# A change to a kernel

A Trainium2 kernel in Tile for eight cores. Each change is traced through the code before it is run; then its result is given, and at the end why.

## The inputs

From the reference program:

~~~python
kernel_name = 'mk_xattn_ffn_d1_seqx_r2_aa3513'
~~~

The reference program's inputs, by name, type and shape, before any split over the cores:

~~~text
x: bfloat16 [8, 512, 512]
ctx_1024: bfloat16 [8, 77, 512]
L0_xattn_Wq: bfloat16 [512, 512]
L0_xattn_bq: bfloat16 [512]
L0_xattn_Wk: bfloat16 [512, 512]
L0_xattn_bk: bfloat16 [512]
L0_xattn_Wv: bfloat16 [512, 512]
L0_xattn_bv: bfloat16 [512]
L0_xattn_Wo: bfloat16 [512, 512]
L0_xattn_bo: bfloat16 [512]
L0_ffn_ln1_weight: bfloat16 [512]
L0_ffn_ln1_bias: bfloat16 [512]
L0_ffn_ln2_weight: bfloat16 [512]
L0_ffn_ln2_bias: bfloat16 [512]
L0_ffn_qkv_weight: bfloat16 [768, 512]
L0_ffn_proj_weight: bfloat16 [512, 512]
L0_ffn_router_weight: bfloat16 [512, 8]
L0_ffn_moe_w1: bfloat16 [8, 512, 1024]
L0_ffn_moe_w2: bfloat16 [8, 1024, 512]
~~~

## The kernel

This version passes the check below.

~~~python
import concourse.bass as bass
from concourse import mybir
from concourse.masks import make_identity
AF = mybir.ActivationFunctionType
OP = mybir.AluOpType
F32 = mybir.dt.float32
BF = mybir.dt.bfloat16
I32 = mybir.dt.int32
U32 = mybir.dt.uint32
ET = mybir.EngineType
AX = mybir.AxisListType
GROUP = [list(range(8))]
EPS = 1e-5
CAP = 1280.0
NEG = -1.0e30
SCALE = 1.0 / (32.0 ** 0.5)
HALF = 256
def input_shard_spec():
    return {}
def kernel(tc, ins, outs):
    nc = tc.nc
    out = outs[0]
    V, S, G, PE = nc.vector, nc.scalar, nc.gpsimd, nc.tensor
    x_rows = ins["x"].rearrange("s (q r) d -> (s q) r d", r=32)
    ctx_rows = ins["ctx_1024"].rearrange("s k d -> (s k) d")
    pid = nc.partition_id()
    with (
        tc.sbuf_pool(name="const", bufs=1) as cp,
        tc.sbuf_pool(name="wts", bufs=1) as wp,
        tc.sbuf_pool(name="keep", bufs=1) as kp,
        tc.psum_pool(name="ps", bufs=1) as pp,
    ):
        nbank = [0]
        def bank(dtype=F32, n=512, i=None):
            if i is None:
                nbank[0] = (nbank[0] + 1) % 8
                i = nbank[0]
            return pp.tile([128, n], dtype, name=f"b{i}")
        ident = cp.tile([128, 128], BF, name="ident")
        make_identity(nc, ident[:])
        ones = cp.tile([128, 128], BF, name="ones")
        V.memset(ones[:], 1.0)
        tri = cp.tile([128, 128], BF, name="tri")
        V.memset(tri[:], 1.0)
        mhalf = cp.tile([128, 4], F32, name="mhalf")
        V.memset(mhalf[:], -0.5)
        mall = cp.tile([77, 8, 3, 4], BF, name="mall")
        V.memset(mall[:], 1.0)
        fall = cp.tile([128, 8, 8], F32, name="fall")
        V.memset(fall[:], 1.0)
        rows = kp.tile([24, 128], BF, name="rows")
        xt = kp.tile([128, 4, 512], BF, name="xt")
        resid = kp.tile([128, 4, 512], F32, name="resid")
        z = kp.tile([128, 4, 512], BF, name="z")
        vecs = kp.tile([128, 24], F32, name="vecs")
        rw = kp.tile([128, 4, 8], BF, name="rw")
        lg = kp.tile([128, 4, 8], F32, name="lg")
        def warm(n, i):
            b = bank(i=i)
            for _ in range(n):
                PE.matmul(b[:], ident[:], ones[:].unsqueeze(1).to_broadcast([128, 4, 128]), start=True, stop=True)
        with tc.sbuf_pool(name="A", bufs=1) as ap_, tc.manual_schedule(engines={ET.PE, ET.DVE, ET.Activation, ET.Pool, ET.SP}):
            a1_cm = tc.sbuf_pool(name="A1", bufs=1)
            a1 = a1_cm.__enter__()
            ctx = a1.tile([77, 512], BF, name="ctx")
            wk = a1.tile([128, 4, 512], BF, name="wA")
            wv = ap_.tile([128, 4, 512], BF, name="wB")
            wq = a1.tile([128, 4, 512], BF, name="wq")
            bvb = ap_.tile([128, 512], BF, name="bvb")
            bob = ap_.tile([128, 512], BF, name="bob")
            qkvr = a1.tile([128, 6, 512], BF, name="qkvr")
            def wview(n):
                return ins[n].rearrange("(k p) d -> p k d", p=128)
            qv = ins["L0_ffn_qkv_weight"].rearrange("(g c d) h -> g d c h", g=4, c=6, d=32)
            for i, n in enumerate(["L0_xattn_bq", "L0_xattn_bk", "L0_ffn_ln1_weight", "L0_ffn_ln1_bias", "L0_ffn_ln2_weight", "L0_ffn_ln2_bias"]):
                nc.scalar.dma_start(rows[4 * i : 4 * i + 4, :], ins[n].rearrange("(m p) -> m p", p=128))
            nc.scalar.dma_start(bvb[:], ins["L0_xattn_bv"][:].partition_broadcast(128))
            nc.scalar.dma_start(bob[:], ins["L0_xattn_bo"][:].partition_broadcast(128))
            nc.scalar.dma_start(rw[:], wview("L0_ffn_router_weight"))
            nc.sync.dma_start(wk[:], wview("L0_xattn_Wk"))
            nc.sync.dma_start(ctx[:], ins["ctx_1024"][bass.ds(pid, 1), :, :].rearrange("a k d -> (a k) d"))
            nc.sync.dma_start(xt[:], x_rows[:, bass.ds(pid * 4, 4), :])
            nc.sync.dma_start(wv[:], wview("L0_xattn_Wv"))
            nc.sync.dma_start(wq[:], wview("L0_xattn_Wq"))
            for g in range(4):
                nc.sync.dma_start(qkvr[32 * g : 32 * g + 32, :, :], qv[g])
            KW = 4 * 77
            kva = a1.tile([128, 8, KW + 528], BF, name="kva")
            cc_cm = tc.collective(replica_groups=GROUP, shared_outs=[kva[:]], sems=1)
            cc = cc_cm.__enter__()
            kvm = a1.tile([128, KW + 528], BF, name="kvm")
            vm = kvm[:, KW:].rearrange("p (h d) -> p h d", h=16)
            G.memset(kvm[:, KW:], 0.0)
            G.memset(vm[0:77, :, 32:33], 1.0)
            G.affine_select(mall[:], mall[:], pattern=[[4, 8], [32, 3], [1, 4]], compare_op=OP.is_ge, fill=0.0, base=0, channel_multiplier=-1)
            maskX = cp.tile([77, 12], BF, name="maskX")
            pid_p = G.partition_id()
            G.tensor_copy(maskX[:], mall[:, bass.ds(pid_p, 1), :, :].rearrange("p a b c -> p (a b c)"))
            warm(14, 7)
            bvec = bank(BF, 1024, i=0)
            PE.transpose(bvec[:, 0:24], rows[:], ident[0:24, 0:24])
            bq, bk = vecs[:, 0:4], vecs[:, 4:8]
            l1w, l1b, l2w, l2b = vecs[:, 8:12], vecs[:, 12:16], vecs[:, 16:20], vecs[:, 20:24]
            ctxT = a1.tile([128, 4, 77], BF, name="ctxT")
            b = bank(BF, 1024, i=1)
            for k in range(4):
                PE.transpose(b[:, k * 128 : k * 128 + 77], ctx[:, k * 128 : k * 128 + 128], ident[0:77, 0:77])
            S.copy(ctxT[:], b[:, 0:512].rearrange("p (k c) -> p k c", k=4)[:, :, 0:77])
            b = bank(i=2)
            for m in range(4):
                for k in range(4):
                    PE.matmul(b[:, m * 77 : m * 77 + 77], wk[:, k, m * 128 : m * 128 + 128], ctxT[:, k, :], start=(k == 0), stop=(k == 3))
            mva = ap_.tile([128, 4, 2], F32, name="mva")
            ra = ap_.tile([128, 4], F32, name="ra")
            def xstats(t):
                st = ap_.tile([128, 6], F32, name=f"sta{t}")
                V.bn_stats(st[:], xt[:, t, :])
                V.bn_aggr(mva[:, t, :], st[:])
                if t == 3:
                    V.tensor_scalar(ra[:], mva[:, :, 1], EPS, None, op0=OP.add)
                    G.tensor_tensor(ra[:], ra[:], mhalf[:], op=OP.pow)
            def xnorm(t):
                xn = a1.tile([128, 512], BF, name=f"xn{t % 2}")
                V.tensor_scalar(xn[:], xt[:, t, :], mva[:, t, 0:1], ra[:, t : t + 1], op0=OP.subtract, op1=OP.mult)
                return xn
            for t in range(4):
                xstats(t)
            V.tensor_copy(vecs[:], bvec[:, 0:24])
            V.tensor_tensor(
                kvm[:, 0:KW].rearrange("p (m c) -> p m c", m=4), b[:, 0:KW].rearrange("p (m c) -> p m c", m=4),
                bk.unsqueeze(2).to_broadcast([128, 4, 77]), op=OP.add,
            )
            b = bank(i=3)
            for k in range(4):
                PE.matmul(b[0:77, :], ctxT[:, k, :], wv[:, k, :], start=(k == 0), stop=(k == 3))
            xn0 = xnorm(0)
            V.tensor_tensor(
                vm[0:77, :, 0:32], b[0:77, :].rearrange("p (h d) -> p h d", h=16), bvb[0:77, :].rearrange("p (h d) -> p h d", h=16), op=OP.add,
            )
            inc = cc.remote_dma_broadcast_einops(kva[:], kvm[:], remote_sem=cc.sems[0], repeat="R p f -> S p R f")
            cc.wait_inc(cc.sems[0], inc, acquire=[kva[:]])
            cc_cm.__exit__(None, None, None)
            wo = ap_.tile([128, 4, 512], BF, name="wB")
            prr = a1.tile([128, 4, 512], BF, name="wA")
            V.tensor_copy(wo[0:1, 0, 0:1], kvm[0:1, KW : KW + 1])
            w1s, w2s = {}, {}
            nc.sync.dma_start(wo[:], wview("L0_xattn_Wo"))
            nc.sync.dma_start(prr[:], wview("L0_ffn_proj_weight"))
            def fetch(e):
                a = w1s[e] = wp.tile([128, 4, 1024], BF, name=f"w1{e % 6}")
                nc.sync.dma_start(a[:], ins["L0_ffn_moe_w1"][e].rearrange("(k p) f -> p k f", p=128))
                c = w2s[e] = wp.tile([128, 8, 512], BF, name=f"w2{e % 6}")
                nc.sync.dma_start(c[:], ins["L0_ffn_moe_w2"][e].rearrange("(k p) f -> p k f", p=128))
            for e in range(6):
                fetch(e)
            xnT = a1.tile([128, 4, 128, 4], BF, name="xnT")
            for t in range(4):
                xn = xn0 if t == 0 else xnorm(t)
                b = bank(BF, 1024, i=4 + t % 2)
                for k in range(4):
                    PE.transpose(b[:, k * 128 : k * 128 + 128], xn[:, k * 128 : k * 128 + 128], ident[:])
                (V.tensor_copy if t == 1 else S.copy)(xnT[:, :, :, t], b[:, 0:512].rearrange("p (k c) -> p k c", k=4))
            QT = a1.tile([128, 4, 512], BF, name="QT")
            for m in range(4):
                b = bank(i=m)
                for k in range(4):
                    PE.matmul(b[:], wq[:, k, m * 128 : m * 128 + 128], xnT[:, k, :, :].rearrange("p c t -> p (c t)"), start=(k == 0), stop=(k == 3))
                if m % 2:
                    V.tensor_scalar(QT[:, m, :], b[:], bq[:, m : m + 1], None, op0=OP.add)
                else:
                    S.activation(QT[:, m, :], b[:], AF.Identity, bias=bq[:, m : m + 1])
            x1 = ap_.tile([128, 4, 512], F32, name="x1")
            for t in range(4):
                G.tensor_tensor(x1[:, t, :], xt[:, t, :], bob[:], op=OP.add)
            WT = ap_.tile([128, 4, 6, 128], BF, name="WT")
            WTu = a1.tile([128, 4, 6, 128], BF, name="WTu")
            l1bc = ap_.tile([128, 4], BF, name="l1bc")
            V.tensor_copy(l1bc[:], l1b)
            for k in range(4):
                b = bank(BF, 1024, i=4 + k)
                for c in range(6):
                    PE.transpose(b[:, c * 128 : c * 128 + 128], qkvr[:, c, k * 128 : k * 128 + 128], ident[:])
                S.copy(WTu[:, k, :, :].rearrange("p c d -> p (c d)"), b[:, 0:768])
                V.tensor_scalar(WT[:, k, :, :].rearrange("p c d -> p (c d)"), b[:, 0:768], l1w[:, k : k + 1], None, op0=OP.mult)
            G.affine_select(tri[:], tri[:], pattern=[[1, 128]], compare_op=OP.is_gt, fill=0.0, base=0, channel_multiplier=-1)
            iota256 = cp.tile([128, HALF], BF, name="iota256")
            G.iota(iota256[:], pattern=[[1, HALF]], base=0, channel_multiplier=0, allow_small_or_imprecise_dtypes=True)
            iotaf = cp.tile([128, HALF], F32, name="iotaf")
            G.iota(iotaf[:], pattern=[[1, HALF]], base=0, channel_multiplier=0, allow_small_or_imprecise_dtypes=True)
            iota8 = cp.tile([128, 8], F32, name="iota8")
            G.iota(iota8[:], pattern=[[1, 8]], base=0, channel_multiplier=0, allow_small_or_imprecise_dtypes=True)
            pi = cp.tile([128, 1], I32, name="pi")
            G.iota(pi[:], pattern=[[0, 1]], base=0, channel_multiplier=1)
            cs = cp.tile([128, 8, 16], F32, name="cs")
            G.iota(cs[:], pattern=[[1, 8], [0, 16]], base=0, channel_multiplier=0, allow_small_or_imprecise_dtypes=True)
            cil = cp.tile([128, 8, 16], F32, name="cil")
            G.iota(cil[:], pattern=[[0, 8], [1, 16]], base=0, channel_multiplier=0, allow_small_or_imprecise_dtypes=True)
            G.affine_select(fall[:], fall[:], pattern=[[1, 8], [-1, 8]], compare_op=OP.is_gt, fill=0.0, base=0, channel_multiplier=0)
            less = cp.tile([128, 8], F32, name="less")
            G.tensor_copy(less[:], fall[:, bass.ds(pid_p, 1), :].rearrange("p a b -> p (a b)"))
            def masks():
                pil = cp.tile([128, 1], I32, name="pil")
                V.tensor_scalar(pil[:], pi[:], 15, None, op0=OP.bitwise_and)
                psi = cp.tile([128, 1], I32, name="psi")
                V.tensor_scalar(psi[:], pi[:], 4, None, op0=OP.arith_shift_right)
                V.tensor_copy(pf[:, 0:1], pil[:])
                V.tensor_copy(pf[:, 1:2], psi[:])
                V.tensor_copy(pf[:, 2:3], pi[:])
                V.tensor_scalar(cs[:], cs[:], pf[:, 1:2], None, op0=OP.is_ge)
                V.tensor_scalar(cil[:], cil[:], pf[:, 0:1], None, op0=OP.is_equal)
                V.tensor_tensor(cs[:], cs[:], cil[:], op=OP.mult)
                V.tensor_scalar(maskB[:], cs[:].rearrange("p a b -> p (a b)"), 1.0, -NEG, op0=OP.subtract, op1=OP.mult)
            pf = cp.tile([128, 3], F32, name="pf")
            maskB = cp.tile([128, 128], BF, name="maskB")
            aoT = ap_.tile([128, 4, 512], BF, name="aoT")
            rall = ap_.tile([128, 8, 16], F32, name="rall")
            def normalise(av, grp, ao):
                for q in range(2):
                    a3 = av[q][:, 0:264].rearrange("p (h d) -> p h d", h=8)
                    V.reciprocal(rall[:, grp, 8 * q : 8 * q + 8], a3[:, :, 32])
                for q in range(2):
                    a3 = av[q][:, 0:264].rearrange("p (h d) -> p h d", h=8)
                    V.tensor_tensor(
                        ao[:, 256 * q : 256 * q + 256].rearrange("p (h d) -> p h d", h=8), a3[:, :, 0:32],
                        rall[:, grp, 8 * q : 8 * q + 8].unsqueeze(2).to_broadcast([128, 8, 32]), op=OP.mult,
                    )
            def xscores(sp):
                pt = (a1.tile([128, 4, 512], BF, name="wq") if sp % 2 else a1.tile([128, 6, 512], BF, name="qkvr"))[0:77, 0:4, :]
                for jj in range(2):
                    bs = [bank(i=2 * jj), bank(i=2 * jj + 1)]
                    for u in range(2):
                        s = 2 * sp + u
                        for m in range(4):
                            c = (u * 4 + m) * 64
                            for j2 in range(2):
                                j = 2 * jj + j2
                                PE.matmul(
                                    bs[j2][0:77, c : c + 64],
                                    kva[32 * j : 32 * j + 32, s, m * 77 : m * 77 + 77],
                                    QT[32 * j : 32 * j + 32, m, s * 64 : s * 64 + 64],
                                    start=True, stop=True,
                                )
                    for j2 in range(2):
                        S.activation(pt[:, 2 * jj + j2, :], bs[j2][0:77, :], AF.Exp, scale=SCALE)
                    pm = pt[:, 2 * jj : 2 * jj + 2, :].rearrange("p j (u i) -> p (j u) i", u=8)[:, :, 0:12]
                    V.tensor_tensor(pm, pm, maskX[:].unsqueeze(1).to_broadcast([77, 16, 12]), op=OP.mult)
                return pt
            def xvalues(sp, pt):
                av = [bank(i=4), bank(i=5)]
                for h in range(16):
                    for u in range(2):
                        c = (u * 4 + h // 4) * 64
                        PE.matmul(
                            av[h // 8][64 * u : 64 * u + 64, (h % 8) * 33 : (h % 8) * 33 + 33],
                            pt[:, h % 4, c : c + 64],
                            kva[0:77, 2 * sp + u, KW + h * 33 : KW + h * 33 + 33],
                            start=True, stop=True, tile_position=(0, 64 * u),
                        )
                ao = a1.tile([128, 512], BF, name=f"ao{sp % 2}")
                normalise(av, sp, ao)
                return ao
            def xtrans(sp, ao):
                b = bank(BF, 1024, i=6)
                for m in range(4):
                    PE.transpose(b[:, m * 128 : m * 128 + 128], ao[:, m * 128 : m * 128 + 128], ident[:])
                V.tensor_copy(aoT[:, :, sp * 128 : sp * 128 + 128], b[:, 0:512].rearrange("p (m c) -> p m c", m=4))
            PT = ap_.tile([128, 4, 512], BF, name="PT")
            def ptrans(m):
                b = bank(BF, 1024, i=7)
                for o in range(4):
                    PE.transpose(b[:, o * 128 : o * 128 + 128], prr[:, o, m * 128 : m * 128 + 128], ident[:])
                V.tensor_copy(PT[:, m, :], b[:, 0:512])
            brow = ap_.tile([1, 768], BF, name="brow")
            l2bb = a1.tile([128, 4, 128], BF, name="l2bb")
            rwl = ap_.tile([128, 4, 8], BF, name="rwl")
            rwb = ap_.tile([128, 8], F32, name="rwb")
            def biases():
                for c0, n in [(0, 4), (4, 2)]:
                    b = bank(i=7)
                    for k in range(4):
                        PE.matmul(b[0:1, 0 : n * 128], l1bc[:, k : k + 1], WTu[:, k, c0 : c0 + n, :].rearrange("p c d -> p (c d)"), start=(k == 0), stop=(k == 3))
                    S.copy(brow[:, c0 * 128 : (c0 + n) * 128], b[0:1, 0 : n * 128])
                V.tensor_copy(l2bb[:], l2b.unsqueeze(2).to_broadcast([128, 4, 128]))
                V.tensor_tensor(rwl[:], rw[:], l2w.unsqueeze(2).to_broadcast([128, 4, 8]), op=OP.mult)
                b = bank(i=7)
                for k in range(4):
                    PE.matmul(b[:, 0:8], l2bb[:, k, :], rw[:, k, :], start=(k == 0), stop=(k == 3))
                V.tensor_copy(rwb[:], b[:, 0:8])
            p0 = xscores(0)
            biases()
            p1 = xscores(1)
            o0 = xvalues(0, p0)
            ptrans(0)
            p2 = xscores(2)
            o1 = xvalues(1, p1)
            xtrans(0, o0)
            ptrans(1)
            p3 = xscores(3)
            o2 = xvalues(2, p2)
            xtrans(1, o1)
            ptrans(2)
            o3 = xvalues(3, p3)
            xtrans(2, o2)
            ptrans(3)
            warm(3, 7)
            xtrans(3, o3)
            masks()
            a1_cm.__exit__(None, None, None)
            a2_cm = tc.sbuf_pool(name="A2", bufs=1, reuse_waits="tile")
            a2 = a2_cm.__enter__()
            hid = ap_.tile([128, 4, 512], F32, name="hid")
            h1 = hid
            mvb = ap_.tile([128, 4, 2], F32, name="mvb")
            rb = ap_.tile([128, 4, 2], F32, name="rb")
            nmr = ap_.tile([128, 4], F32, name="nmr")
            mvc = ap_.tile([128, 4, 2], F32, name="mvc")
            rc = ap_.tile([128, 4], F32, name="rc")
            VS = a2.tile([128, 4, 4, 33], BF, name="VS")
            V.memset(VS[:, :, :, 32:33], 1.0)
            sv = [{} for _ in range(4)]
            def wo_mm(t):
                b = sv[t]["wo"] = bank(i=[0, 2, 3, 0][t])
                for k in range(4):
                    PE.matmul(b[:], aoT[:, k, bass.ds(t, 128, step=4)], wo[:, k, :], start=(k == 0), stop=(k == 3))
            def wo_post(t):
                V.tensor_tensor(x1[:, t, :], sv[t]["wo"][:], x1[:, t, :], op=OP.add)
                st = ap_.tile([128, 6], F32, name=f"stb{t}")
                V.bn_stats(st[:], x1[:, t, :])
                V.bn_aggr(mvb[:, t, :], st[:])
                V.tensor_scalar(rb[:, t, 0:1], mvb[:, t, 1:2], EPS, None, op0=OP.add)
                V.tensor_scalar(rb[:, t, 1:2], mvb[:, t, 1:2], 1.0 + EPS, EPS * EPS, op0=OP.mult, op1=OP.add)
                G.tensor_tensor(rb[:, t, :], rb[:, t, :], mhalf[:, 0:2], op=OP.pow)
            def ln_one(t):
                ln1 = sv[t]["ln1"] = a2.tile([128, 512], BF, name=f"ln1{t % 2}")
                V.tensor_scalar(ln1[:], x1[:, t, :], mvb[:, t, 0:1], rb[:, t, 1:2], op0=OP.subtract, op1=OP.mult)
                G.tensor_scalar(hid[:, t, :], x1[:, t, :], mvb[:, t, 0:1], rb[:, t, 0:1], op0=OP.subtract, op1=OP.mult)
            def ln_tr(t):
                b = bank(BF, 1024, i=1)
                for k in range(4):
                    PE.transpose(b[:, k * 128 : k * 128 + 128], sv[t]["ln1"][:, k * 128 : k * 128 + 128], ident[:])
                lnT = sv[t]["lnT"] = a2.tile([128, 4, 128], BF, name=f"lnT{t % 2}")
                S.copy(lnT[:].rearrange("p k c -> p (k c)"), b[:, 0:512])
            def qkv(t):
                lnT = sv[t]["lnT"]
                qk = sv[t]["qk"] = a2.tile([128, 5, 128], BF, name=f"qk{t % 2}")
                b = bank(i=4)
                for c in range(4):
                    for k in range(4):
                        PE.matmul(b[:, c * 128 : c * 128 + 128], WT[:, k, c, :], lnT[:, k, :], start=(k == 0), stop=False)
                    PE.matmul(b[:, c * 128 : c * 128 + 128], brow[:, c * 128 : c * 128 + 128], ones[0:1, :], start=False, stop=True)
                b2 = bank(i=5)
                for k in range(4):
                    PE.matmul(b2[:, 0:128], WT[:, k, 4, :], lnT[:, k, :], start=(k == 0), stop=False)
                PE.matmul(b2[:, 0:128], brow[:, 512:640], ones[0:1, :], start=False, stop=True)
                for k in range(4):
                    PE.matmul(b2[:, 128:256], lnT[:, k, :], WT[:, k, 5, :], start=(k == 0), stop=False)
                PE.matmul(b2[:, 128:256], ones[0:1, :], brow[:, 640:768], start=False, stop=True)
                S.copy(qk[:, 0:4, :].rearrange("p c d -> p (c d)"), b[:])
                V.tensor_copy(qk[:, 4, :], b2[:, 0:128])
                V.tensor_copy(VS[:, t, :, 0:32], b2[:, 128:256].rearrange("p (g d) -> p g d", g=4))
            def scores(t):
                qk = sv[t]["qk"]
                bs = [None] * 4
                for g in [2, 3, 0, 1]:
                    bs[g] = bank(i=4 + g)
                    PE.matmul(bs[g][:], ident[:], maskB[:].unsqueeze(1).to_broadcast([128, 4, 128]), start=True, stop=False)
                for g in range(4):
                    PE.matmul(bs[g][:], qk[32 * g : 32 * g + 32, 4, :], qk[32 * g : 32 * g + 32, 0:4, :], start=False, stop=True)
                pu = sv[t]["pu"] = a2.tile([128, 4, 512], BF, name=f"pu{t % 2}")
                for g in range(4):
                    S.activation(pu[:, g, :], bs[g][:], AF.Exp, scale=SCALE)
            def values(t):
                av = [bank(i=2), bank(i=3)]
                for h in range(16):
                    g, m = h // 4, h % 4
                    PE.matmul(
                        av[h // 8][:, (h % 8) * 33 : (h % 8) * 33 + 33], sv[t]["pu"][:, g, m * 128 : m * 128 + 128], VS[:, t, g, :],
                        start=True, stop=True,
                    )
                ao = sv[t]["ao"] = a2.tile([128, 512], BF, name=f"ap{t % 2}")
                normalise(av, 4 + t, ao)
            def ao_tr(t):
                b = bank(BF, 1024, i=1)
                for m in range(4):
                    PE.transpose(b[:, m * 128 : m * 128 + 128], sv[t]["ao"][:, m * 128 : m * 128 + 128], ident[:])
                ao2 = sv[t]["ao2"] = a2.tile([128, 4, 128], BF, name=f"ao2{t % 2}")
                S.copy(ao2[:].rearrange("p m c -> p (m c)"), b[:, 0:512])
            def proj(t):
                b = bank(i=0)
                for m in range(4):
                    PE.matmul(b[:], sv[t]["ao2"][:, m, :], PT[:, m, :], start=(m == 0), stop=(m == 3))
                V.tensor_tensor(h1[:, t, :], b[:], hid[:, t, :], op=OP.add)
                st = ap_.tile([128, 6], F32, name=f"stc{t}")
                V.bn_stats(st[:], h1[:, t, :])
                V.bn_aggr(mvc[:, t, :], st[:])
                V.tensor_scalar(rc[:, t : t + 1], mvc[:, t, 1:2], EPS, None, op0=OP.add)
                G.tensor_tensor(rc[:, t : t + 1], rc[:, t : t + 1], mhalf[:, 0:1], op=OP.pow)
            def ln_two(t):
                V.tensor_scalar(z[:, t, :], h1[:, t, :], mvc[:, t, 0:1], rc[:, t : t + 1], op0=OP.subtract, op1=OP.mult)
                G.tensor_tensor(resid[:, t, :], h1[:, t, :], x1[:, t, :], op=OP.add)
            def z_tr(t):
                b = bank(BF, 1024, i=6)
                for k in range(4):
                    PE.transpose(b[:, k * 128 : k * 128 + 128], z[:, t, k * 128 : k * 128 + 128], ident[:])
                xT = sv[t]["xT"] = a2.tile([128, 4, 128], BF, name=f"xT{t % 2}")
                S.copy(xT[:].rearrange("p k c -> p (k c)"), b[:, 0:512])
            def logits(t):
                b = bank(i=7)
                for k in range(4):
                    PE.matmul(b[:, 0:8], sv[t]["xT"][:, k, :], rwl[:, k, :], start=(k == 0), stop=(k == 3))
                V.tensor_tensor(lg[:, t, :], b[:, 0:8], rwb[:], op=OP.add)
            for t in range(3):
                wo_mm(t)
            stages = [(7, ln_two), (8, logits), (6, proj), (5, ao_tr), (4, values), (2, qkv), (3, scores), (7, z_tr), (1, ln_one), (1, ln_tr), (0, wo_post)]
            for step in range(12):
                for off, f in stages:
                    if 0 <= step - off < 4:
                        f(step - off)
                if step == 0:
                    wo_mm(3)
            a2_cm.__exit__(None, None, None)
        m8 = kp.tile([128, 4, 8], F32, name="m8")
        ix = kp.tile([128, 4, 8], U32, name="ix")
        for t in range(4):
            V.max(m8[:, t, :], lg[:, t, :])
            V.max_index(ix[:, t, :], m8[:, t, :], lg[:, t, :])
        ixf = kp.tile([128, 4, 2], F32, name="ixf")
        V.tensor_copy(ixf[:], ix[:, :, 0:2])
        oh = [kp.tile([128, 4, 8], F32, name=f"oh{i}") for i in range(2)]
        for i in range(2):
            V.tensor_tensor(oh[i][:], iota8[:].unsqueeze(1).to_broadcast([128, 4, 8]), ixf[:, :, i : i + 1].to_broadcast([128, 4, 8]), op=OP.is_equal)
        M = kp.tile([128, 4, 8], F32, name="M")
        V.tensor_tensor(M[:], oh[0][:], oh[1][:], op=OP.add)
        Ms = kp.tile([128, 3, 8], BF, name="Ms")
        V.tensor_tensor(Ms[:, 0:2, :], M[:, bass.ds(0, 2, step=2), :], M[:, bass.ds(1, 2, step=2), :], op=OP.add)
        V.tensor_tensor(Ms[:, 2, :], Ms[:, 0, :], Ms[:, 1, :], op=OP.add)
        b = bank(i=7)
        PE.matmul(b[:, 0:16], tri[:], Ms[:, 0:2, :].rearrange("p a e -> p (a e)"), start=True, stop=True)
        PE.matmul(b[:, 16:32], ones[:], Ms[:, 0:2, :].rearrange("p a e -> p (a e)"), start=True, stop=True)
        cf = kp.tile([1, 3, 16], F32, name="cf")
        ci = kp.tile([1, 16, 3], I32, name="ci")
        V.tensor_scalar(cf[:, 0, :], b[0:1, 16:32], 1.0, None, op0=OP.max)
        V.tensor_scalar(cf[:, 1, :], b[0:1, 16:32], 128.0, 127.0, op0=OP.is_gt, op1=OP.mult)
        V.tensor_scalar(cf[:, 2, :], b[0:1, 16:32], 128.0, 511.0, op0=OP.is_gt, op1=OP.mult)
        V.tensor_scalar(cf[:, 1:3, :], cf[:, 1:3, :], 1.0, None, op0=OP.add)
        V.tensor_copy(ci[:], cf[:].rearrange("p a b -> p b a"))
        R = kp.tile([128, 4, 8], F32, name="R")
        R4 = R[:].rearrange("p (a u) e -> p a u e", u=2)
        M4 = M[:].rearrange("p (a u) e -> p a u e", u=2)
        rk = b[:, 0:16].rearrange("p (a e) -> p a e", a=2)
        V.tensor_scalar(R4[:, :, 0, :], rk, 1.0, None, op0=OP.add)
        V.tensor_tensor(R4[:, :, 1, :], R4[:, :, 0, :], M4[:, :, 0, :], op=OP.add)
        V.tensor_tensor(R[:], R[:], M[:], op=OP.mult)
        V.tensor_scalar(R[:], R[:], -1.0, None, op0=OP.add)
        allc = kp.tile([128, 8, 8], BF, name="allc")
        with tc.collective(replica_groups=GROUP, shared_outs=[allc[:]], sems=1) as cc:
            (recv,) = cc.sems
            inc = cc.remote_dma_broadcast_einops(allc[:], Ms[:, 2, :], remote_sem=recv, repeat="R p e -> S p R e")
            cc.wait_inc(recv, inc, acquire=[allc[:]])
        dd = kp.tile([128, 4, 1], F32, name="dd")
        V.tensor_tensor(dd[:], m8[:, :, 1:2], m8[:, :, 0:1], op=OP.subtract)
        ee = kp.tile([128, 4, 1], F32, name="ee")
        S.activation(ee[:], dd[:], AF.Exp)
        p1 = kp.tile([128, 4, 1], F32, name="p1")
        V.tensor_scalar(p1[:], ee[:], 1.0, None, op0=OP.add)
        V.reciprocal(p1[:], p1[:])
        p2 = kp.tile([128, 4, 1], F32, name="p2")
        V.tensor_tensor(p2[:], p1[:], ee[:], op=OP.mult)
        pe_ = kp.tile([128, 4, 8], F32, name="pe_")
        V.tensor_tensor(oh[0][:], oh[0][:], p1[:].to_broadcast([128, 4, 8]), op=OP.mult)
        V.tensor_tensor(oh[1][:], oh[1][:], p2[:].to_broadcast([128, 4, 8]), op=OP.mult)
        V.tensor_tensor(pe_[:], oh[0][:], oh[1][:], op=OP.add)
        pre = kp.tile([128, 4, 8], F32, name="pre")
        V.memset(pre[:, 0, :], 0.0)
        for t in range(3):
            V.tensor_tensor(pre[:, t + 1, :], pre[:, t, :], M[:, t, :], op=OP.add)
        tot = kp.tile([128, 8], F32, name="tot")
        V.tensor_reduce(tot[:], allc[:].rearrange("p r e -> p e r"), axis=AX.X, op=OP.add)
        totb = kp.tile([128, 8], BF, name="totb")
        V.tensor_copy(totb[:], tot[:])
        lessc = kp.tile([128, 8, 8], F32, name="lessc")
        V.tensor_tensor(lessc[:], allc[:], less[:].unsqueeze(2).to_broadcast([128, 8, 8]), op=OP.mult)
        lsum = kp.tile([128, 8], F32, name="lsum")
        V.tensor_reduce(lsum[:], lessc[:].rearrange("p r e -> p e r"), axis=AX.X, op=OP.add)
        b = bank(i=6)
        PE.matmul(b[:, 0:8], tri[:], totb[:], start=True, stop=True)
        V.tensor_tensor(lsum[:], lsum[:], b[:, 0:8], op=OP.add)
        ok = kp.tile([128, 4, 8], F32, name="ok")
        V.tensor_tensor(ok[:], pre[:], lsum[:].unsqueeze(1).to_broadcast([128, 4, 8]), op=OP.add)
        V.tensor_scalar(ok[:], ok[:], CAP, None, op0=OP.is_lt)
        TW = kp.tile([128, 4, 8, 3], BF, name="TW")
        V.tensor_tensor(TW[:, :, :, 2], pe_[:], ok[:], op=OP.mult)
        V.tensor_copy(TW[:, :, :, 0], pf[:, 2:3].unsqueeze(1).to_broadcast([128, 4, 8]))
        for t in range(4):
            V.memset(TW[:, t, :, 1], float(128 * (t % 2)))
        with tc.sbuf_pool(name="B", bufs=1) as bp, tc.sbuf_pool(name="By", bufs=3) as by:
            yT = [bp.tile([128, 4, HALF], BF, name=f"yT{i}") for i in range(2)]
            for i in range(2):
                G.memset(yT[i][:], 0.0)
            every = bp.tile([128, 8, 4, 512], BF, name="every")
            out_rows = out.rearrange("s (q r) d -> (s q) r d", r=32).rearrange("p (c t) d -> p c t d", t=4)
            skip = "the counts were clamped when they were stored"
            steps = [(0, e) for e in range(8)] + [(1, e) for e in range(7, -1, -1)]
            N = len(steps)
            st = [{} for _ in steps]
            STs = [bp.tile([128, 8, 2, HALF], BF, name=f"ST{i}") for i in range(2)]
            tks = [bp.tile([128, 16, 4], F32, name=f"tk{i}") for i in range(2)]
            def load(eng, cols, cv):
                _, v = nc.values_load_multi_w_load_instructions(cv[:, 0:cols], engines=[eng], min_val=1, max_val=512, skip_runtime_bounds_check_because=skip)
                return v
            def sel(n):
                hf, e = steps[n]
                d = st[n]
                q = n % 8
                rp, rpt, rpw = PE.shape_register(q), PE.shape_register(8 + q), PE.shape_register(16 + q)
                rv, rvw = V.shape_register(q), V.shape_register(8 + q)
                rs = S.shape_register(q)
                cv = ci[0:1, 8 * hf + e, :]
                c, w128, w512 = load(ET.PE, 3, cv)
                PE.move_shape([rp, rpt, rpw], [[(1, c)], [(1, w128)], [(1, w512)]])
                c, w128, w512 = load(ET.DVE, 3, cv)
                V.move_shape([rv, rvw], [[(1, c)], [(1, w512)]])
                (c,) = load(ET.Activation, 1, cv)
                S.move_shape([rs], [[(1, c), (HALF, 2)]])
                d.update(rp=rp, rpt=rpt, rpw=rpw, rv=rv, rvw=rvw, rs=rs, e=e, hf=hf)
                d["ST"] = STs[hf][:, e, :, :]
                d["X"] = bp.tile([128, 4, HALF], BF, name=f"xe{n % 2}")
                d["H"] = bp.tile([128, 8, HALF], BF, name=f"hT{n % 2}")
            def onehot(n):
                hf, e = steps[n]
                for u in range(2):
                    V.tensor_scalar(STs[hf][:, e, u, :], iota256[:], R[:, 2 * hf + u, e : e + 1], None, op0=OP.is_equal)
            def dispatch(n, kk):
                d = st[n]
                b = bank(i=2)
                for k2 in range(2):
                    k = 2 * kk + k2
                    for u in range(2):
                        PE.matmul(
                            b[:, k2 * HALF : k2 * HALF + HALF].shape_from_register(d["rp"]), z[:, 2 * d["hf"] + u, k * 128 : k * 128 + 128],
                            d["ST"][:, u, :].shape_from_register(d["rp"]), start=(u == 0), stop=(u == 1),
                        )
                for k2 in range(2):
                    k = 2 * kk + k2
                    V.tensor_scalar(
                        d["X"][:, k, :].shape_from_register(d["rv"]), b[:, k2 * HALF : k2 * HALF + HALF].shape_from_register(d["rv"]),
                        l2w[:, k : k + 1], l2b[:, k : k + 1], op0=OP.mult, op1=OP.add,
                    )
            def fc1(n, ff):
                d = st[n]
                b = bank(i=3 + ff % 2)
                for f2 in range(2):
                    f = 2 * ff + f2
                    for k in range(4):
                        PE.matmul(
                            b[:, f2 * HALF : f2 * HALF + HALF].shape_from_register(d["rp"]), w1s[d["e"]][:, k, f * 128 : f * 128 + 128],
                            d["X"][:, k, :].shape_from_register(d["rp"]), start=(k == 0), stop=(k == 3),
                        )
                S.activation(
                    d["H"][:, 2 * ff : 2 * ff + 2, :].rearrange("p a b -> p (a b)").shape_from_register(d["rs"]),
                    b[:].shape_from_register(d["rs"]), AF.Gelu_apprx_tanh,
                )
            def fc2(n, hh):
                d = st[n]
                b = bank(i=5 + hh)
                for h2 in range(2):
                    h = 2 * hh + h2
                    for f in range(8):
                        PE.matmul(
                            b[:, h2 * HALF : h2 * HALF + HALF].shape_from_register(d["rp"]), w2s[d["e"]][:, f, h * 128 : h * 128 + 128],
                            d["H"][:, f, :].shape_from_register(d["rp"]), start=(f == 0), stop=(f == 7),
                        )
                S.activation(
                    yT[n % 2][:, 2 * hh : 2 * hh + 2, :].rearrange("p a b -> p (a b)").shape_from_register(d["rs"]),
                    b[:].shape_from_register(d["rs"]), AF.Copy,
                )
            def slots(hf):
                b = bank(i=7)
                for e in range(8):
                    for j in range(2):
                        c = (2 * e + j) * 4
                        for u in range(2):
                            PE.matmul(b[:, c : c + 3], STs[hf][:, e, u, j * 128 : j * 128 + 128], TW[:, 2 * hf + u, e, :], start=(u == 0), stop=(u == 1))
                tk = tks[hf]
                V.tensor_copy(tk[:, :, 0:3], b[:, 0:64].rearrange("p (a c) -> p a c", c=4)[:, :, 0:3])
                V.tensor_tensor(tk[:, :, 0:1], tk[:, :, 0:1], tk[:, :, 1:2], op=OP.add)
            def weigh(n):
                d = st[n]
                tk = tks[d["hf"]]
                W = d["W"] = by.tile([128, 2, HALF], BF, name="W")
                for j in range(2):
                    a = 2 * d["e"] + j
                    (G if j else V).tensor_scalar(W[:, j, :], iotaf[:], tk[:, a, 0:1], tk[:, a, 2:3], op0=OP.is_equal, op1=OP.mult)
            def back(n):
                d = st[n]
                Y = yT[n % 2]
                y = d["y"] = by.tile([128, 2, 512], BF, name="y")
                b = bank(BF, 1024, i=7)
                for h in range(4):
                    PE.transpose(b[:, h * 128 : h * 128 + 128], Y[:, h, 0:128], ident[:])
                for h in range(4):
                    PE.matmul(b[:, 512 + h * 128 : 640 + h * 128].shape_from_register(d["rpt"]), Y[:, h, 128:256], ident[:].shape_from_register(d["rpt"]), start=True, stop=True, is_transpose=True)
                V.tensor_copy(y[:, 0, :], b[:, 0:512])
                V.tensor_copy(y[:, 1, :].shape_from_register(d["rvw"]), b[:, 512:1024].shape_from_register(d["rvw"]))
            acc = {}
            def combine(n):
                d = st[n]
                first, last = n % 8 == 0, n % 8 == 7
                if first:
                    acc[0], acc[1] = bank(i=0), bank(i=1)
                for u in range(2):
                    PE.matmul(acc[u][:], d["W"][:, 0, u * 128 : u * 128 + 128], d["y"][:, 0, :], start=first, stop=False)
                    PE.matmul(acc[u][:].shape_from_register(d["rpw"]), d["W"][:, 1, u * 128 : u * 128 + 128], d["y"][:, 1, :].shape_from_register(d["rpw"]), start=False, stop=last)
                if last:
                    t0 = 2 * d["hf"]
                    with tc.collective(replica_groups=GROUP, shared_outs=[every[:, :, t0, :], every[:, :, t0 + 1, :]], sems=2) as cc:
                        for u in range(2):
                            t = t0 + u
                            fin = bp.tile([128, 512], BF, name=f"fin{u}")
                            V.tensor_tensor(fin[:], acc[u][:], resid[:, t, :], op=OP.add)
                            inc = cc.remote_dma_broadcast_einops(every[:, :, t, :], fin[:], remote_sem=cc.sems[u], repeat="R p f -> S p R f")
                            cc.wait_inc(cc.sems[u], inc, acquire=[every[:, :, t, :]])
                            nc.sync.dma_start(out_rows[:, :, t, :], every[:, :, t, :])
            with tc.manual_schedule(engines={ET.PE, ET.DVE, ET.Activation}):
                sel(0)
                onehot(0)
                sel(1)
                dispatch(0, 0)
                onehot(1)
                dispatch(0, 1)
                onehot(2)
                extra = {0: [3, 4], 1: [5, 6], 2: [7], 3: [8, 9], 4: [10, 11], 5: [12, 13], 6: [14, 15]}
                for n in range(N + 3):
                    nxt, one, two = n + 1 < N, n < N, 1 <= n <= N
                    if n + 2 < N:
                        sel(n + 2)
                    if n == 3:
                        weigh(0)
                    if 3 <= n <= N + 1:
                        weigh(n - 2)
                    if nxt:
                        dispatch(n + 1, 0)
                    if one:
                        fc1(n, 0)
                        fc1(n, 1)
                    if two:
                        fc2(n - 1, 0)
                    if nxt:
                        dispatch(n + 1, 1)
                    if one:
                        fc1(n, 2)
                        fc1(n, 3)
                    for m in extra.get(n, []):
                        onehot(m)
                    if two:
                        fc2(n - 1, 1)
                    if 2 <= n <= N + 1:
                        back(n - 2)
                    if n >= 3:
                        combine(n - 3)
                    if n in (2, 7):
                        slots(n // 7)
                    e = {1: 6, 2: 7, 9: 1, 10: 0}.get(n)
                    if e is not None:
                        fetch(e)
~~~

## The check

Each version is built for the chip and then run in the instruction-level simulator with its race detector on. The run must end, and the outputs must be finite and agree with the reference within bounds. A version can fail by a data race, a semaphore race, a deadlock, NaN or inf, wrong values, a read of memory that it has not written, or a refusal by the build. The simulator fills memory that was never written with NaN and refuses most reads of bytes that still belong to an earlier tile. Tile gives a tile its slot at its first write; tiles of one tag take their slots in the order in which the code first writes them, while other ready work may be reordered; a deadlock over slots is found when the kernel is built.

## Change 1, to the kernel above

~~~diff
--- before.py
+++ after.py
@@ -120,7 +120,7 @@
                     V.tensor_scalar(ra[:], mva[:, :, 1], EPS, None, op0=OP.add)
                     G.tensor_tensor(ra[:], ra[:], mhalf[:], op=OP.pow)
             def xnorm(t):
-                xn = a1.tile([128, 512], BF, name=f"xn{t % 2}")
+                xn = a1.tile([128, 512], BF, name=f"xn{t}")
                 V.tensor_scalar(xn[:], xt[:, t, :], mva[:, t, 0:1], ra[:, t : t + 1], op0=OP.subtract, op1=OP.mult)
                 return xn
             for t in range(4):
@@ -133,6 +133,7 @@
             b = bank(i=3)
             for k in range(4):
                 PE.matmul(b[0:77, :], ctxT[:, k, :], wv[:, k, :], start=(k == 0), stop=(k == 3))
+            warm(2, 1)
             xn0 = xnorm(0)
             V.tensor_tensor(
                 vm[0:77, :, 0:32], b[0:77, :].rearrange("p (h d) -> p h d", h=16), bvb[0:77, :].rearrange("p (h d) -> p h d", h=16), op=OP.add,
@@ -156,11 +157,15 @@
             xnT = a1.tile([128, 4, 128, 4], BF, name="xnT")
             for t in range(4):
                 xn = xn0 if t == 0 else xnorm(t)
-                b = bank(BF, 1024, i=4 + t % 2)
+                b = bank(BF, 1024, i=4 + t)
                 for k in range(4):
                     PE.transpose(b[:, k * 128 : k * 128 + 128], xn[:, k * 128 : k * 128 + 128], ident[:])
-                (V.tensor_copy if t == 1 else S.copy)(xnT[:, :, :, t], b[:, 0:512].rearrange("p (k c) -> p k c", k=4))
+                S.copy(xnT[:, :, :, t], b[:, 0:512].rearrange("p (k c) -> p k c", k=4))
             QT = a1.tile([128, 4, 512], BF, name="QT")
+            WT = ap_.tile([128, 4, 6, 128], BF, name="WT")
+            WTu = a1.tile([128, 4, 6, 128], BF, name="WTu")
+            l1bc = ap_.tile([128, 4], BF, name="l1bc")
+            V.tensor_copy(l1bc[:], l1b)
             for m in range(4):
                 b = bank(i=m)
                 for k in range(4):
@@ -169,19 +174,14 @@
                     V.tensor_scalar(QT[:, m, :], b[:], bq[:, m : m + 1], None, op0=OP.add)
                 else:
                     S.activation(QT[:, m, :], b[:], AF.Identity, bias=bq[:, m : m + 1])
+                b = bank(BF, 1024, i=4 + m)
+                for c in range(6):
+                    PE.transpose(b[:, c * 128 : c * 128 + 128], qkvr[:, c, m * 128 : m * 128 + 128], ident[:])
+                S.copy(WTu[:, m, :, :].rearrange("p c d -> p (c d)"), b[:, 0:768])
+                V.tensor_scalar(WT[:, m, :, :].rearrange("p c d -> p (c d)"), b[:, 0:768], l1w[:, m : m + 1], None, op0=OP.mult)
             x1 = ap_.tile([128, 4, 512], F32, name="x1")
             for t in range(4):
                 G.tensor_tensor(x1[:, t, :], xt[:, t, :], bob[:], op=OP.add)
-            WT = ap_.tile([128, 4, 6, 128], BF, name="WT")
-            WTu = a1.tile([128, 4, 6, 128], BF, name="WTu")
-            l1bc = ap_.tile([128, 4], BF, name="l1bc")
-            V.tensor_copy(l1bc[:], l1b)
-            for k in range(4):
-                b = bank(BF, 1024, i=4 + k)
-                for c in range(6):
-                    PE.transpose(b[:, c * 128 : c * 128 + 128], qkvr[:, c, k * 128 : k * 128 + 128], ident[:])
-                S.copy(WTu[:, k, :, :].rearrange("p c d -> p (c d)"), b[:, 0:768])
-                V.tensor_scalar(WT[:, k, :, :].rearrange("p c d -> p (c d)"), b[:, 0:768], l1w[:, k : k + 1], None, op0=OP.mult)
             G.affine_select(tri[:], tri[:], pattern=[[1, 128]], compare_op=OP.is_gt, fill=0.0, base=0, channel_multiplier=-1)
             iota256 = cp.tile([128, HALF], BF, name="iota256")
             G.iota(iota256[:], pattern=[[1, HALF]], base=0, channel_multiplier=0, allow_small_or_imprecise_dtypes=True)
@@ -191,27 +191,31 @@
             G.iota(iota8[:], pattern=[[1, 8]], base=0, channel_multiplier=0, allow_small_or_imprecise_dtypes=True)
             pi = cp.tile([128, 1], I32, name="pi")
             G.iota(pi[:], pattern=[[0, 1]], base=0, channel_multiplier=1)
-            cs = cp.tile([128, 8, 16], F32, name="cs")
-            G.iota(cs[:], pattern=[[1, 8], [0, 16]], base=0, channel_multiplier=0, allow_small_or_imprecise_dtypes=True)
-            cil = cp.tile([128, 8, 16], F32, name="cil")
+            cs = a1.tile([128, 8, 16], F32, name="cs")
+            G.iota(cs[:], pattern=[[1, 8], [0, 16]], base=16, channel_multiplier=0, allow_small_or_imprecise_dtypes=True)
+            cil = a1.tile([128, 8, 16], F32, name="cil")
             G.iota(cil[:], pattern=[[0, 8], [1, 16]], base=0, channel_multiplier=0, allow_small_or_imprecise_dtypes=True)
             G.affine_select(fall[:], fall[:], pattern=[[1, 8], [-1, 8]], compare_op=OP.is_gt, fill=0.0, base=0, channel_multiplier=0)
             less = cp.tile([128, 8], F32, name="less")
             G.tensor_copy(less[:], fall[:, bass.ds(pid_p, 1), :].rearrange("p a b -> p (a b)"))
+            pf = cp.tile([128, 1], F32, name="pf")
+            maskL = ap_.tile([128, 128], BF, name="maskL")
+            maskR = ap_.tile([128, 128], BF, name="maskR")
             def masks():
-                pil = cp.tile([128, 1], I32, name="pil")
-                V.tensor_scalar(pil[:], pi[:], 15, None, op0=OP.bitwise_and)
-                psi = cp.tile([128, 1], I32, name="psi")
-                V.tensor_scalar(psi[:], pi[:], 4, None, op0=OP.arith_shift_right)
-                V.tensor_copy(pf[:, 0:1], pil[:])
-                V.tensor_copy(pf[:, 1:2], psi[:])
-                V.tensor_copy(pf[:, 2:3], pi[:])
-                V.tensor_scalar(cs[:], cs[:], pf[:, 1:2], None, op0=OP.is_ge)
-                V.tensor_scalar(cil[:], cil[:], pf[:, 0:1], None, op0=OP.is_equal)
-                V.tensor_tensor(cs[:], cs[:], cil[:], op=OP.mult)
-                V.tensor_scalar(maskB[:], cs[:].rearrange("p a b -> p (a b)"), 1.0, -NEG, op0=OP.subtract, op1=OP.mult)
-            pf = cp.tile([128, 3], F32, name="pf")
-            maskB = cp.tile([128, 128], BF, name="maskB")
+                pr = cp.tile([128, 1], I32, name="pr")
+                V.tensor_scalar(pr[:], pi[:], 31, None, op0=OP.bitwise_and)
+                prf = cp.tile([128, 2], F32, name="prf")
+                V.tensor_copy(prf[:, 0:1], pr[:])
+                V.tensor_copy(pf[:], pi[:])
+                V.tensor_scalar(prf[:, 1:2], prf[:, 0:1], 24.0, None, op0=OP.is_equal)
+                lt = a1.tile([128, 128], F32, name="lt")
+                c2, c1 = cs[:].rearrange("p a b -> p (a b)"), cil[:].rearrange("p a b -> p (a b)")
+                V.tensor_scalar(lt[:], c2, prf[:, 0:1], None, op0=OP.is_lt)
+                V.tensor_scalar(c2, c2, prf[:, 0:1], prf[:, 1:2], op0=OP.is_equal, op1=OP.add)
+                V.tensor_scalar(c1, c1, prf[:, 0:1], None, op0=OP.is_equal)
+                V.tensor_tensor(maskL[:], c1, c2, op=OP.add)
+                V.tensor_tensor(lt[:], lt[:], c1, op=OP.subtract)
+                V.tensor_scalar(maskR[:], lt[:], NEG, None, op0=OP.mult)
             aoT = ap_.tile([128, 4, 512], BF, name="aoT")
             rall = ap_.tile([128, 8, 16], F32, name="rall")
             def normalise(av, grp, ao):
@@ -256,7 +260,7 @@
                             kva[0:77, 2 * sp + u, KW + h * 33 : KW + h * 33 + 33],
                             start=True, stop=True, tile_position=(0, 64 * u),
                         )
-                ao = a1.tile([128, 512], BF, name=f"ao{sp % 2}")
+                ao = a1.tile([128, 512], BF, name=f"xn{sp % 2}")
                 normalise(av, sp, ao)
                 return ao
             def xtrans(sp, ao):
@@ -269,9 +273,9 @@
                 b = bank(BF, 1024, i=7)
                 for o in range(4):
                     PE.transpose(b[:, o * 128 : o * 128 + 128], prr[:, o, m * 128 : m * 128 + 128], ident[:])
-                V.tensor_copy(PT[:, m, :], b[:, 0:512])
-            brow = ap_.tile([1, 768], BF, name="brow")
-            l2bb = a1.tile([128, 4, 128], BF, name="l2bb")
+                S.copy(PT[:, m, :], b[:, 0:512])
+            brow = ap_.tile([128, 768], BF, name="brow")
+            G.memset(brow[:], 0.0)
             rwl = ap_.tile([128, 4, 8], BF, name="rwl")
             rwb = ap_.tile([128, 8], F32, name="rwb")
             def biases():
@@ -279,32 +283,33 @@
                     b = bank(i=7)
                     for k in range(4):
                         PE.matmul(b[0:1, 0 : n * 128], l1bc[:, k : k + 1], WTu[:, k, c0 : c0 + n, :].rearrange("p c d -> p (c d)"), start=(k == 0), stop=(k == 3))
-                    S.copy(brow[:, c0 * 128 : (c0 + n) * 128], b[0:1, 0 : n * 128])
-                V.tensor_copy(l2bb[:], l2b.unsqueeze(2).to_broadcast([128, 4, 128]))
+                    S.copy(brow[0:1, c0 * 128 : (c0 + n) * 128], b[0:1, 0 : n * 128])
+                l2bb = a1.tile([128, 512], BF, name="xn2")[:].rearrange("p (k c) -> p k c", k=4)
+                V.tensor_copy(l2bb, l2b.unsqueeze(2).to_broadcast([128, 4, 128]))
                 V.tensor_tensor(rwl[:], rw[:], l2w.unsqueeze(2).to_broadcast([128, 4, 8]), op=OP.mult)
                 b = bank(i=7)
                 for k in range(4):
                     PE.matmul(b[:, 0:8], l2bb[:, k, :], rw[:, k, :], start=(k == 0), stop=(k == 3))
                 V.tensor_copy(rwb[:], b[:, 0:8])
             p0 = xscores(0)
-            biases()
             p1 = xscores(1)
             o0 = xvalues(0, p0)
-            ptrans(0)
             p2 = xscores(2)
             o1 = xvalues(1, p1)
             xtrans(0, o0)
-            ptrans(1)
             p3 = xscores(3)
+            biases()
             o2 = xvalues(2, p2)
             xtrans(1, o1)
-            ptrans(2)
             o3 = xvalues(3, p3)
             xtrans(2, o2)
+            masks()
+            ptrans(0)
+            ptrans(1)
+            warm(2, 0)
+            xtrans(3, o3)
+            ptrans(2)
             ptrans(3)
-            warm(3, 7)
-            xtrans(3, o3)
-            masks()
             a1_cm.__exit__(None, None, None)
             a2_cm = tc.sbuf_pool(name="A2", bufs=1, reuse_waits="tile")
             a2 = a2_cm.__enter__()
@@ -347,23 +352,23 @@
                 for c in range(4):
                     for k in range(4):
                         PE.matmul(b[:, c * 128 : c * 128 + 128], WT[:, k, c, :], lnT[:, k, :], start=(k == 0), stop=False)
-                    PE.matmul(b[:, c * 128 : c * 128 + 128], brow[:, c * 128 : c * 128 + 128], ones[0:1, :], start=False, stop=True)
+                    PE.matmul(b[:, c * 128 : c * 128 + 128], brow[:, c * 128 : c * 128 + 128], ones[:], start=False, stop=True)
                 b2 = bank(i=5)
                 for k in range(4):
                     PE.matmul(b2[:, 0:128], WT[:, k, 4, :], lnT[:, k, :], start=(k == 0), stop=False)
-                PE.matmul(b2[:, 0:128], brow[:, 512:640], ones[0:1, :], start=False, stop=True)
+                PE.matmul(b2[:, 0:128], brow[:, 512:640], ones[:], start=False, stop=True)
                 for k in range(4):
                     PE.matmul(b2[:, 128:256], lnT[:, k, :], WT[:, k, 5, :], start=(k == 0), stop=False)
-                PE.matmul(b2[:, 128:256], ones[0:1, :], brow[:, 640:768], start=False, stop=True)
+                PE.matmul(b2[:, 128:256], ones[:], brow[:, 640:768], start=False, stop=True)
                 S.copy(qk[:, 0:4, :].rearrange("p c d -> p (c d)"), b[:])
                 V.tensor_copy(qk[:, 4, :], b2[:, 0:128])
                 V.tensor_copy(VS[:, t, :, 0:32], b2[:, 128:256].rearrange("p (g d) -> p g d", g=4))
             def scores(t):
                 qk = sv[t]["qk"]
                 bs = [None] * 4
-                for g in [2, 3, 0, 1]:
+                for g in range(4):
                     bs[g] = bank(i=4 + g)
-                    PE.matmul(bs[g][:], ident[:], maskB[:].unsqueeze(1).to_broadcast([128, 4, 128]), start=True, stop=False)
+                    PE.matmul(bs[g][:], maskL[32 * g : 32 * g + 32, :], maskR[32 * g : 32 * g + 32, :].unsqueeze(1).to_broadcast([32, 4, 128]), start=True, stop=False)
                 for g in range(4):
                     PE.matmul(bs[g][:], qk[32 * g : 32 * g + 32, 4, :], qk[32 * g : 32 * g + 32, 0:4, :], start=False, stop=True)
                 pu = sv[t]["pu"] = a2.tile([128, 4, 512], BF, name=f"pu{t % 2}")
@@ -411,8 +416,8 @@
                 V.tensor_tensor(lg[:, t, :], b[:, 0:8], rwb[:], op=OP.add)
             for t in range(3):
                 wo_mm(t)
-            stages = [(7, ln_two), (8, logits), (6, proj), (5, ao_tr), (4, values), (2, qkv), (3, scores), (7, z_tr), (1, ln_one), (1, ln_tr), (0, wo_post)]
-            for step in range(12):
+            stages = [(4, logits), (1, qkv), (3, proj), (2, values), (0, wo_post), (1, scores), (2, ao_tr), (3, ln_two), (0, ln_one), (0, ln_tr), (3, z_tr)]
+            for step in range(8):
                 for off, f in stages:
                     if 0 <= step - off < 4:
                         f(step - off)
@@ -490,7 +495,7 @@
         V.tensor_scalar(ok[:], ok[:], CAP, None, op0=OP.is_lt)
         TW = kp.tile([128, 4, 8, 3], BF, name="TW")
         V.tensor_tensor(TW[:, :, :, 2], pe_[:], ok[:], op=OP.mult)
-        V.tensor_copy(TW[:, :, :, 0], pf[:, 2:3].unsqueeze(1).to_broadcast([128, 4, 8]))
+        V.tensor_copy(TW[:, :, :, 0], pf[:].unsqueeze(1).to_broadcast([128, 4, 8]))
         for t in range(4):
             V.memset(TW[:, t, :, 1], float(128 * (t % 2)))
         with tc.sbuf_pool(name="B", bufs=1) as bp, tc.sbuf_pool(name="By", bufs=3) as by:
~~~

### Trace

1. Diff in order.
- `xnorm`: tags xn0/xn1 become xn0..xn3.
- `warm(2, 1)` added: PE writes bank 1.
- xnT loop: banks 4..7 instead of 4/5, and all evacuations on ScalarE.
- qkvr transposes (WT, WTu, l1bc) merged into the QT loop: banks m and 4+m.
- `cs`, `cil` move to pool a1, with `cs` base 16. `maskB` becomes `maskL`/`maskR` with new arithmetic, and `pf` shrinks to [128,1].
- `ao` takes tags xn0/xn1, `l2bb` takes xn2, and `brow` becomes 128 rows with a Pool memset.
- `ptrans` evacuates on ScalarE. The calls to `biases`, `masks`, `ptrans` and `warm` are reordered.
- `qkv` bias matmuls use K=128; the `scores` mask matmul uses K=32 per g.
- `stages` gets new offsets and a new order, with 8 steps.
- `TW` reads `pf[:]`.

2. Front part, banks. `warm(2, 1)` needs bank 1, whose earlier tile is read by `S.copy(ctxT[:], ...)` long before. The helper's `b` is local, so the outer `b` (bank 3) still feeds `vm`. In the xnT loop banks 4..7 are taken once each; bank 7 was last a warm bank with no reader. In the QT loop, trip m=0 writes bank 0 (earlier `bvec`, read by the `vecs` copy), then bank 4 (read by the xnT copy of t=0). Trip m=3 uses banks 3 and 7, whose readers also come earlier. `QT` is read out of `b` before `b` is rebound.

3. Tags xn0..xn3. `o0` takes xn0 after the t=0 transposes. `o2` takes xn0 again after `xtrans(0, o0)`, which is called before `o2 = xvalues(2, p2)`; `xtrans(1, o1)` likewise precedes `o3`. `l2bb` takes xn2 after the t=2 transposes. Shapes agree at 512 BF columns. `p2` reuses qkvr after `o0` has been issued, and `p3` reuses wq after `o1`. No cycle appears in this part.

4. Mask arithmetic. Let r = p & 31. `maskL` row r is: for r<16, the one-hot of il == r; for 16..23, the one-hot of a == r-16; for 24, all ones (from `prf[:, 1:2]`); above that, zero. `maskR` is NEG*([16+a < r] - [il == r]). The sum over r for key j and query i is NEG*(1 - [il equal] + [a_i < a_j]). With equal il and a_i >= a_j this is -NEG+NEG of the same bf16 value, exactly 0. Otherwise it is NEG or 2*NEG, finite, and exp gives 0. Rows 25..31 multiply 0 by a finite number. The result matches the old mask.

5. Mask operand legality. Do different row tiles share a bank? Row group g writes only bank 4+g, and the `qk` matmul of the same g uses the same row group. The PSUM page of the Trainium skill warns about different row tiles writing one bank at once; here each concurrent row group has its own bank.

6. `brow`. `G.memset(brow[:], 0.0)` writes all 128 rows, then `S.copy(brow[0:1, ...])` fills row 0. Against `ones[:]` with K=128 the sum is row 0 alone. No unwritten byte is read.

7. Space. a1 swaps ao0, ao1 and l2bb (3 KiB) for xn2, xn3, cs, cil and lt (3.5 KiB). ap_ gains 512 B; cp loses about 1.25 KiB. Growth is negligible. `lt`, `cs` and `cil` are finished in `masks()`, called before `a1_cm.__exit__`.

8. New pipeline, data order per t. `wo_post`, `ln_one`, `ln_tr` run at step t; `qkv`, `scores` at t+1; `values`, `ao_tr` at t+2; `proj`, `ln_two`, `z_tr` at t+3; `logits` at t+4. The last is `logits(3)` at step 7, inside `range(8)`. Every `sv` key is set before it is read. The SBUF t%2 tags hold: `ln_tr(t+2)` at step t+2 follows `qkv(t)` at t+1, and `scores(t+2)` at t+3 follows `values(t)` at t+2.

9. New pipeline, banks. `wo_mm` is unchanged: `bank(i=[0, 2, 3, 0][t])`. Before the loop t=0,1,2 fill banks 0, 2, 3; `wo_mm(3)` takes bank 0 after step 0. The reader is `V.tensor_tensor(x1[:, t, :], sv[t]["wo"][:], x1[:, t, :], op=OP.add)` in `wo_post(t)`. The pool has `bufs=1` and tag `b{i}`, so the next tile of a bank can have its slot only when every accessor of the earlier one is done.
- Step 0: `wo_post(0)` reads bank 0, `ln_one(0)`, `ln_tr(0)` (bank 1); then `wo_mm(3)` takes bank 0, whose reader is already issued.
- Step 1: `qkv(0)` banks 4,5; `wo_post(1)` reads bank 2; `scores(0)` banks 4..7; the rest follow.
- Step 2: `qkv(1)`, `values(0)`, `wo_post(2)`, and so on.

10. Step 2 in detail: is bank 3 free for `values(0)`? It takes `av = [bank(i=2), bank(i=3)]`. Bank 2 was read by `wo_post(1)` in step 1. Bank 3 still holds the `wo_mm(2)` tile, whose reader `wo_post(2)` comes after `values` in the list `(2, values), (0, wo_post)`. The PE matmuls for h = 8..15 write `av[1]`, so they need the DVE read in `wo_post(2)`. On DVE, `normalise(av, 4 + t, ao)` comes first: `V.reciprocal(rall[:, grp, 8 * q : 8 * q + 8], a3[:, :, 32])` with q=1 reads `av[1]` and needs those matmuls.

11. Can DVE run `wo_post(2)` first? `tc.manual_schedule(engines={ET.PE, ET.DVE, ...})` covers this block and fixes both queues in code order, and the PSUM page describes VectorE's queue as strict FIFO. So the cycle is: `wo_post(2)` after `normalise` on DVE, `normalise` after the `av[1]` matmuls, those matmuls after `wo_post(2)`. Nothing breaks it; `wo_post(2)` has its own data ready but stands behind the blocked reciprocal.

12. Did the old version have this? There `values(0)` ran at step 4 and `wo_post(2)` at step 2, so the release came first. The shorter offsets removed the distance.

13. A second case of the same kind: at step 3 `(3, proj)` precedes `(0, wo_post)`. `proj(0)` writes bank 0, still held by `wo_mm(3)`, read by `wo_post(3)` later in the step. DVE's `h1` add in `proj(0)` stands ahead of `wo_post(3)`, giving another cycle.

14. Remaining banks: `z_tr` (6) and `logits` (7) have their readers issued before `scores` of the next step takes 6 and 7; `logits(s-4)` stands first in its step. Bank 1 alternates `ao_tr` and `ln_tr`, each read at once by ScalarE. `TW` reads `pf[:]` with the same [128,1] shape, written in `masks()`.

15. Weighing. The mask, the bias rows and the tags hold. The bank 3 cycle at step 2 is certain on the fixed queue orders and is met before the bank 0 cycle at step 3. The forecast is a deadlock over PSUM slots, expected to be reported when the kernel is built.

Verdict before the run: it deadlocks (chance of passing: 3 in 100).

### Result

The version deadlocked.

~~~text
concourse.bass_interp.DeadlockException: Deadlock detected!
Tile b3_977 (needed by I-986, InstMatmult from kernel.py::381) is waiting for a slot of tag 'b3' (without tag= or offset=, a tile's tag is its name) of pool 'ps' (bufs=1); all of that tag's slots are held by b3_843.
Tile w10_1757 (needed by I-1758, InstDMACopy from kernel.py::152) is waiting for a slot of tag 'w10' (without tag= or offset=, a tile's tag is its name) of pool 'wts' (bufs=1); all of that tag's slots are held by w10_257.
Tile w20_1759 (needed by I-1760, InstDMACopy from kernel.py::154) is waiting for a slot of tag 'w20' (without tag= or offset=, a tile's tag is its name) of pool 'wts' (bufs=1); all of that tag's slots are held by w20_259.
Tile w11_1932 (needed by I-1933, InstDMACopy from kernel.py::152) is waiting for a slot of tag 'w11' (without tag= or offset=, a tile's tag is its name) of pool 'wts' (bufs=1); all of that tag's slots are held by w11_261.
Tile w21_1934 (needed by I-1935, InstDMACopy from kernel.py::154) is waiting for a slot of tag 'w21' (without tag= or offset=, a tile's tag is its name) of pool 'wts' (bufs=1); all of that tag's slots are held by w21_263.
If the tiles on a line above must be live at the same time, raise bufs= for their tag or give some of them another tag.
Core 0, ins I-987, InstMatmult from kernel.py::381 deadlocked waiting for instruction I-986, InstMatmult from kernel.py::381 to start in instruction I-987
Core 0, ins I-988, InstMatmult from kernel.py::381 deadlocked waiting for instruction I-986, InstMatmult from kernel.py::381 to start in instruction I-988
Core 0, ins I-990, InstMatmult from kernel.py::381 deadlocked waiting for instruction I-987, InstMatmult from kernels/tile_own_5
~~~

## Trying a fix

Steps 10 and 11 found it: `b3_977`, needed by I-986, is the `av[1]` tile of `values(0)`; holder `b3_843` is the `wo_mm(2)` tile. `wo_post` must precede `values` and, for step 13's bank 0, `proj`. Reordering `stages` serves both and keeps the short offsets.

~~~diff
--- before.py
+++ after.py
@@ -417,5 +417,5 @@
             for t in range(3):
                 wo_mm(t)
-            stages = [(4, logits), (1, qkv), (3, proj), (2, values), (0, wo_post), (1, scores), (2, ao_tr), (3, ln_two), (0, ln_one), (0, ln_tr), (3, z_tr)]
+            stages = [(4, logits), (1, qkv), (0, wo_post), (3, proj), (2, values), (1, scores), (2, ao_tr), (3, ln_two), (0, ln_one), (0, ln_tr), (3, z_tr)]
             for step in range(8):
                 for off, f in stages:
~~~

At step 2 `wo_post(2)` reads bank 3 before `values(0)` takes it; at step 3 `wo_post(3)` reads bank 0 before `proj(0)` takes it. `wo_post` needs only `wo_mm`, `x1` and the constant `mhalf`, all issued earlier, so moving it forward adds no cycle. Tile sizes and counts are unchanged. The remaining risk is a fault the deadlock hid, in the new mask or the shared tags; the code shows none. Chance of passing: 88 in 100.

The patched version passed the check.

The run confirms that the new order in `stages` builds, and that the mask, `brow` and tag changes give accepted values; the patched version was not run on a chip. It cures the fault for the check, and the short offsets stay. It gives up having the `proj` and `values` work of a step stand ahead of that step's `wo_post` on VectorE. Putting `(0, wo_post)` still earlier in `stages` would meet the same need.

## Why change 1 failed

The deciding rule comes from the message and from `bufs=1` in the code: one slot per tag, held until every access to its tile is done, with `ET.PE` and `ET.DVE` kept in code order. In the kernel before the change, `wo_post(2)` ran at step 2 and `values(0)` at step 4, while `wo_post(3)` ran at step 3 and `proj(0)` at step 6. That distance protected both banks.

On a chip. The build stops while the instructions are being ordered, so no program exists and nothing reaches a chip.

The trace in hindsight. The forecast was right. Steps 9 to 11 decided it, with the right tag and a pair that fits the message. Step 7's figure for `cp` holds: `cs` and `cil` are 512 B each, `maskB` is 256 B, `pf` shrinks by 8 B, `pil` and `psi` together take 8 B, and `pr` and `prf` add 12 B, so the loss is 1284 B before any padding, about 1.25 KiB. The second cycle, that of step 13, was not run separately; the patched version has neither. Its pass settles the doubts about the masks, `brow` and the xn tags in the simulator.

To carry over. When a software pipeline's stage offsets are shortened under a manual schedule, list for each tag with few slots the last accesses of the tile that holds the slot and the first writer of the tile that takes it next. Check, including within one step, that no such access stands in its engine's order behind an instruction that waits, directly or through other engines, for that first write. Placing the reader ahead of the writer's stage in the code is a simple way to ensure this, but a reader placed later is safe where no such cycle forms.
